# A change to a kernel

A Trainium2 kernel in raw Bass. Each change is traced through the code before it is run; then its result is given, and at the end why.

## The inputs

From the reference program:

~~~python
kernel_name = 'mk_macaron_d1_jaxref_r8_d56d55'
_drawn_inputs = setup_inputs
def setup_inputs(seed: int=0):
    np.random.seed(seed)
    _w = jnp.asarray
    def _L0_attn_setup():
        import jax, jax.numpy as jnp
        import numpy as np
        import math
        N_EMBD = 128
        N_HEAD = 16
        BLOCK_SIZE = 128
        B, T = (4, 128)
        key = jax.random.key(seed)
        ks = jax.random.split(key, 7)
        C = N_EMBD
        return {'x': jax.random.normal(ks[0], (B, T, C), dtype=jnp.float32), 'Wqk': jax.random.normal(ks[1], (C, 2 * C), dtype=jnp.float32) * 0.02, 'bqk': jnp.zeros((2 * C,), dtype=jnp.float32), 'Wgate': jax.random.normal(ks[2], (C, N_HEAD), dtype=jnp.float32) * 0.02, 'bgate': jnp.zeros((N_HEAD,), dtype=jnp.float32), 'Wproj': jax.random.normal(ks[3], (C, C), dtype=jnp.float32) * 0.02, 'bproj': jnp.zeros((C,), dtype=jnp.float32)}
    _L0_attn_in = _L0_attn_setup()
    def _L0_ffn_setup():
        import jax, jax.numpy as jnp
        import numpy as np
        B, T, D, E = (4, 128, 128, 8)
        HD = 4 * D
        key = jax.random.key(seed)
        k1, k2, k3, k4 = jax.random.split(key, 4)
        std = 0.5 * D ** (-0.5)
        bound = 3.0 ** 0.5 * std
        x = jax.random.normal(k1, (B, T, D), dtype=jnp.float32)
        router_w = jax.random.normal(k2, (E, D), dtype=jnp.float32) * 0.02
        expert_fc = jax.random.uniform(k3, (E, D, HD), dtype=jnp.float32, minval=-bound, maxval=bound)
        expert_proj = jax.random.normal(k4, (E, D, HD), dtype=jnp.float32) * 0.02
        return {'x': x, 'router_w': router_w, 'expert_fc': expert_fc, 'expert_proj': expert_proj}
    _L0_ffn_in = _L0_ffn_setup()
    _d = {'L0_attn_x': _L0_attn_in['x'], 'L0_attn_Wqk': _L0_attn_in['Wqk'], 'L0_attn_bqk': _L0_attn_in['bqk'], 'L0_attn_Wgate': _L0_attn_in['Wgate'], 'L0_attn_bgate': _L0_attn_in['bgate'], 'L0_attn_Wproj': _L0_attn_in['Wproj'], 'L0_attn_bproj': _L0_attn_in['bproj'], 'L0_ffn_router_w': _L0_ffn_in['router_w'], 'L0_ffn_expert_fc': _L0_ffn_in['expert_fc'], 'L0_ffn_expert_proj': _L0_ffn_in['expert_proj']}
    _x0 = _d['L0_attn_x']
    _d['L0_attn_x'] = jax.random.normal(jax.random.fold_in(jax.random.key(seed), 1), (8, 512, 128), dtype=_x0.dtype)
    del _x0
    return _d
def setup_inputs(seed=0):
    import zlib
    import numpy as np
    out = dict(_drawn_inputs(seed))
    spreads = {'L0_attn_bqk': (0.0, 0.8), 'L0_attn_bgate': (0.0, 0.8), 'L0_attn_bproj': (0.0, 0.1)}
    factors = {'L0_attn_Wqk': 8.0, 'L0_attn_Wgate': 8.0, 'L0_attn_Wproj': 8.0}
    for name, (base, spread) in spreads.items():
        noise = np.random.default_rng([zlib.crc32(name.encode()), seed]).standard_normal(out[name].shape)
        drawn = base * np.exp(spread * noise) if base else spread * noise
        out[name] = jnp.asarray(drawn.astype(out[name].dtype))
    for name, factor in factors.items():
        out[name] = (out[name] * factor).astype(out[name].dtype)
    return out
~~~

## The kernel

This version passes the check below. Parts that the changes do not touch are left out, as marked.

~~~python
import concourse.bass as bass
from concourse import mybir
from contextlib import ExitStack
B, T, C = 8, 512, 128
N_TILES = B * T // 128
N_HEADS, HEAD = 16, 8
WINDOWS = [max(4, 128 // 2 ** h) for h in range(N_HEADS)]
DENSE = 4
LIGHT = N_HEADS - DENSE
LC = LIGHT * HEAD
SHIFTS = 4
E, HID = 8, 512
KT = HID // 128
SEG = ((slice(0, 18), slice(18, N_TILES)), (slice(0, 20), slice(20, N_TILES)))
SEG_TILES = [[s.stop - s.start for s in segs] for segs in SEG]
MOST = max(max(n) for n in SEG_TILES) + 1
NB = 40
NBS = [[ns[0] + E, NB] for ns in SEG_TILES]
FULL = [ns[0] - (E - 1) for ns in SEG_TILES]
# ... lines 20 to 36 left out
ROW = 2 * C + 1
# ... lines 38 to 43 left out
BANK_COLS = [sum(128 + PREV[h] for h in (0, 1)), sum(128 + PREV[h] for h in (2, 3))]
# ... lines 45 to 47 left out
CONST = {"ident": 128, "below": 128, "first_of_ties": E, "block_no": max(max(n) for n in NBS), "full_blocks": MOST,
         "token": N_TILES, "head_scale": DENSE, "mask_first": DENSE * 128, "mask_rest": sum(BANK_COLS), "light_mask": LIGHT * 8}
# ... lines 50 to 53 left out
CONST_COLS = _at
SOON = CONST_AT["mask_first"][0]
def macaron(nc, x_in, w_qkg, b_qkg, w_q4, w_k4, b_q4, b_k4, w_proj, b_proj, w_router, w_fc, w_out, consts, out):
# ... lines 57 to 60 left out
    with ctx:
        def sb(name, shape, dt=f32):
            return ctx.enter_context(nc.sbuf_tensor(name, shape, dt))
        def sem(name):
            return ctx.enter_context(nc.semaphore(name))
        bank = [ctx.enter_context(nc.psum_tensor(f"bank{i}", [128, 512], f32)) for i in range(8)]
# ... lines 67 to 69 left out
        rows = sb("rows", [128, N_TILES, ROW])
        xn, x, token = rows[:, :, 0:C], rows[:, :, C:2 * C], rows[:, :, 2 * C]
        late = sb("late", [128, N_TILES * C + 2 * DENSE * 256])
        yg = late[:, 0:N_TILES * C].rearrange("p (n c) -> p n c", c=C)
        P = late[:, N_TILES * C:].rearrange("p (u s k) -> p u s k", u=2, k=128)
# ... lines 75 to 92 left out
        cst = sb("cst", [128, CONST_COLS])
        ones = sb("ones", [128, max(128, E * MOST)])
        identb = sb("identb", [128, 128], bf16)
        maskb = sb("maskb", [128, DENSE * 128 + sum(BANK_COLS)], bf16)
        def const(name):
            a, b = CONST_AT[name]
            return cst[:, a:b]
        ident = const("ident")
# ... lines 101 to 145 left out
        qkg = sb("qkg", [128, 2, 4, QKG])
        ks = sb("ks", [128, 2, SHIFTS, 4, LC])
        ks4 = sb("ks4", [128, 2, SHIFTS, 4, HEAD])
        prod = sb("prod", [128, SHIFTS, 4, LC])
        prod4 = sb("prod4", [128, SHIFTS, 4, HEAD])
        part = sb("part", [128, 4, LC, SHIFTS])
        part4 = sb("part4", [128, 4, HEAD, SHIFTS])
        sc = sb("sc", [128, 4, LIGHT, 8])
        scm = sb("scm", [128, 8 * 4 * LIGHT])
        pl = sb("pl", [128, 8 * 4 * LIGHT])
        pl4 = pl[:, :].rearrange("p (t h s) -> p t h s", s=8, t=4)
        osh = sb("osh", [128, 4, LC])
        nmax = sb("nmax", [128, 4, DENSE])
        PT = sb("PT", [128, 2, SLOTS, 128])
        v_side = sb("v_side", [128, 2, 3, (DENSE - 1) * HV])
        gl = sb("gl", [128, 4, N_HEADS])
        ge = sb("ge", [128, 2, 4, N_HEADS])
        gsum = sb("gsum", [128, 4])
        dg = sb("dg", [128, 4, N_HEADS])
        lmax, gmax, o4 = small["lmax"], small["gmax"], small["o4"]
        den = small["den"].rearrange("p (t h) -> p t h", t=4)
        rc = small["rc"].rearrange("p (t h) -> p t h", t=4)
        fac_l = small["fac_l"].rearrange("p (t h) -> p t h", t=4)
        fac_d = sb("fac_d", [128, 4, DENSE])
        gated = fcb[:, 0, :].rearrange("p (t c) -> p t c", t=4)
        gT = fcb[:, 1, :]
        rows_d = nc.dram_tensor("rows_d", [NB * 128, C], f32, kind="Internal")
        late_rows_d = nc.dram_tensor("late_rows_d", [NB * 128, ROW], f32, kind="Internal")
        y_d = nc.dram_tensor("y_d", [NB * 128, C], f32, kind="Internal")
        k_d = nc.dram_tensor("k_d", [PAD + B * T, LC], f32, kind="Internal")
        x_v = x_in.rearrange("b t c -> (b t) c").rearrange("(n p) c -> p n c", p=128)
        out_rows = out.rearrange("b t c -> (b t) c")
        x_in_s = [sem(f"x_loaded{n}") for n in range(len(X_IN))]
        const_s = sem("constants_loaded")
        late_const_s = sem("masks_loaded")
        route_w_s = sem("router_weights_loaded")
        ffn_w_s = sem("expert_weights_loaded")
        att_w_s = sem("attention_weights_loaded")
        cleared_s = sem("buffers_cleared")
        ones_s = sem("side_ones_set")
        zero_s = sem("dram_padding_zeroed")
        no_row_s = sem("row_without_token_ready")
        no_token_s = sem("rows_without_token_stored")
        xid_s = [sem(f"late_rows_loaded{n}") for n in range(5)]
        masks_s = sem("masks_cast")
        step_s = sem("vector_step")
        xres_s = sem("residual_updated")
        mean_s = sem("means_ready")
        cent_s = sem("rows_centred")
        sq_s = sem("squares_ready")
        var_s = sem("squares_summed")
        rstd_s = sem("spread_known")
        eps_s = sem("variance_ready")
        root_s = sem("inverse_root_ready")
        norm_s = sem("rows_normalised")
        rt_px_s = sem("route_rows_transposed")
        rt_T_s = sem("route_transposes_copied")
        logit_s = sem("logits_ready")
        read_s = sem("logits_read")
        hot_s = sem("expert_choice_ready")
        so_far_s = sem("running_counts_ready")
        centring_s = sem("centring_matrices_ready")
        wc_px_s = sem("router_weights_centred")
        wrc_s = sem("router_weights_copied")
        rank_s = sem("ranks_ready")
        slot_s = sem("slots_ready")
        expert_s = sem("block_experts_ready")
        scat_s = [sem(f"rows_scattered{n}") for n in range(2)]
        gath_s = [sem(f"outputs_gathered{n}") for n in range(B)]
        ld_s = sem("pair_loaded")
        st_s = [sem(f"block_stored{n}") for n in range(2)]
        px_s = sem("pair_transposed")
        xT_s = sem("pair_transpose_copied")
        h_s = sem("hidden_ready")
        r_s = sem("relu_ready")
        hT_s = sem("hidden_squared")
        py_s = sem("block_output_ready")
        y_s = sem("block_output_copied")
        bias_s = sem("output_bias_added")
        bq_s = sem("query_bias_scaled")
        xb_s = sem("batch_normalised")
        a_px_s = sem("batch_transposed")
        a_xT_s = sem("batch_transpose_copied")
        q_s = sem("dense_queries_ready")
        k_s = sem("dense_keys_ready")
        qkT_s = sem("dense_qk_copied")
        qkg_p_s = sem("qkg_ready")
        qkg_s = sem("qkg_biased")
        kw_s = sem("keys_written")
        ks_s = [sem(f"shifted_keys_loaded{n}") for n in range(2)]
        v_side_s = [sem(f"side_values_loaded{n}") for n in range(2)]
        s_s = sem("dense_scores_ready")
        nmax_s = sem("dense_max_ready")
        p_s = sem("dense_probs_ready")
        pt_s = sem("dense_probs_transposed")
        ptc_s = sem("dense_probs_copied")
        pv_s = sem("dense_outputs_ready")
        lprod_s = sem("light_products_ready")
        lsc_s = sem("light_scores_ready")
        lp_s = sem("light_probs_ready")
        lpart_s = sem("light_parts_ready")
        gl_s = sem("gate_logits_ready")
        ge_s = sem("gates_ready")
        gated_s = sem("gated_ready")
        gp_s = sem("gated_transposed")
        gT_s = sem("gated_copied")
        proj_s = sem("projection_ready")
        att_s = sem("attention_added")
        out_s = sem("output_stored")
        FILL = 8
        LATE = ((0, 8), (8, 2 * CROSS[1]), (2 * CROSS[1], 20), (20, 30), (30, NB))
        def placed(f, h):
            return sum(SEG_TILES[g][h] for g in range(f + 1))
        def probs_after(i, n):
            return 16 * i + 4 + 2 * n
        def by_expert(a, k):
            return a[:, 0:E * k].rearrange("p (e t) -> p e t", e=E)
        def batch(i):
            return slice(4 * i, 4 * i + 4)
        def squares_for(n):
            return early_sq if n < len(LN1) else sq
        def len_of(tiles):
            return tiles.stop - tiles.start
        def runs(lo, hi, alone):
            cuts = sorted({lo, hi, *(c for a in alone for c in (a, a + 1) if lo <= c <= hi)})
            return list(zip(cuts, cuts[1:]))
        def ahead(i, n, k):
            i, n = i + (n + k) // UNITS, (n + k) % UNITS
            return (i, n) if i < B else None
        def unit(n):
            if n == 0:
                return 0, [(h, h * 128, 128) for h in range(DENSE)]
            t, k = (n + 1) // 2, (n - 1) % 2
            return t, [(h, SCORE_AT[h][1], 128 + PREV[h]) for h in (2 * k, 2 * k + 1)]
        def slots(n):
            return range(1, DENSE + 1) if n == 0 else range(3) if n % 2 else range(3, SLOTS)
        block = ctx.enter_context(nc.Block())
        def normalise_batch(eng, i):
            eng.wait_ge(root_s, len(SEG[0]) + [4 * i < tiles.stop for tiles in LN2].index(True))
            if i:
                eng.wait_ge(a_px_s, i)
            eng.tensor_tensor(xb[:, :, :], xn[:, ds(i * 4, 4), :],
                              rstd[:, ds(i * 4, 4)].unsqueeze(2).to_broadcast([128, 4, C]), ALU.mult).then_inc(xb_s, 1)
        def light_products(eng, i, u):
            lq = qkg[:, u, :, LQ:LQ + LC]
            eng.wait_ge(ks_s[u], (i // 2 + 1) * 32 * SHIFTS)
            if i:
                eng.wait_ge(lsc_s, i)
            eng.tensor_tensor(prod4[:, :, :, :], ks4[:, u, :, :, :],
                              lq[:, :, 0:HEAD].unsqueeze(1).to_broadcast([128, SHIFTS, 4, HEAD]), ALU.mult)
            for s in range(SHIFTS):
                ins = eng.tensor_tensor(prod[:, s, :, :], ks[:, u, s, :, :], lq, ALU.mult)
            ins.then_inc(lprod_s, 1)
        def light_parts(eng, i, u):
            eng.wait_ge(lp_s, i + 1)
            eng.tensor_tensor(part4[:, :, :, :].rearrange("p t d s -> p s t d"), ks4[:, u, :, :, :],
                              pl4[:, :, 0, 0:SHIFTS].rearrange("p t s -> p s t").unsqueeze(3).to_broadcast(
                                  [128, SHIFTS, 4, HEAD]), ALU.mult)
            for s in range(SHIFTS):
                ins = eng.tensor_tensor(part[:, :, :, s].rearrange("p t (h d) -> p (t h) d", d=HEAD),
                                        ks[:, u, s, :, :].rearrange("p t (h d) -> p (t h) d", d=HEAD),
                                        pl4[:, :, :, SHIFTS + s].rearrange("p t h -> p (t h)").unsqueeze(2).to_broadcast(
                                            [128, 4 * LIGHT, HEAD]), ALU.mult)
            ins.then_inc(lpart_s, 1)
        def normalise(eng, f, r, tiles):
            eng.wait_ge(*r)
            for t in range(tiles.start, tiles.stop):
                ins = eng.tensor_scalar(xn[:, t, :], x[:, t, :], rowsum[:, t:t + 1], rstd[:, t:t + 1], ALU.add, ALU.mult)
            ins.then_inc(norm_s, 1)
        @block.sync
        def _(sp):
            for n, tiles in enumerate(X_IN):
                sp.dma_start(x[:, tiles, :], x_v[:, tiles, :]).then_inc(x_in_s[n], 16)
            sp.dma_start(cst[:, SOON:], consts[:, SOON:]).then_inc(late_const_s, 16)
            sp.wait_ge(cleared_s, 9)
            for k in range(2):
                sp.dma_start(rows_d[k * NP * 128:(k + 1) * NP * 128, :].rearrange("(p n) c -> p n c", p=128),
                             yg[:, 0:NP, :]).then_inc(zero_s, 16)
            sp.dma_start(k_d[0:PAD, :], yg[0:PAD, 0, 0:LC]).then_inc(zero_s, 16)
            sp.dma_start(fc[:, :, :], w_fc.rearrange("e d h -> d e h")).then_inc(ffn_w_s, 16)
            sp.dma_start(wo[:, :, :, :].rearrange("p e k d -> p (e k) d"),
                         w_out.rearrange("e (k p) d -> p (e k) d", p=128)).then_inc(ffn_w_s, 16)
            for dst, src in ((wqkg, w_qkg), (bqkg, b_qkg.to_broadcast([128, QKG - DENSE]))):
                sp.dma_start(dst[:, 0:DK], src[:, 0:DK]).then_inc(att_w_s, 16)
                sp.dma_start(dst[:, DK:LK].rearrange("p (h d) -> p h d", d=HV)[:, :, 0:HEAD],
                             src[:, LC:LC + DENSE * HEAD].rearrange("p (h d) -> p h d", d=HEAD)).then_inc(att_w_s, 16)
                sp.dma_start(dst[:, LK:QKG], src[:, LC + DENSE * HEAD:QKG - DENSE]).then_inc(att_w_s, 16)
            for dst, src in ((wq4, w_q4), (wk4, w_k4), (bq4, b_q4), (bk4, b_k4), (wproj, w_proj)):
                sp.dma_start(dst[:, :], src).then_inc(att_w_s, 16)
            sp.dma_start(bproj[:, :], b_proj.to_broadcast([128, C])).then_inc(att_w_s, 16)
            def load(f, j):
                src = late_rows_d[ds(j * 256, 256), 0:C] if f else rows_d[ds(j * 256, 256), :]
                sp.dma_start(xs[:, :, :], src.rearrange("(u p) c -> p u c", p=128)).then_inc(ld_s, 16)
            def load_late(f, k):
                if f:
                    a, b = LATE[k]
                    sp.dma_start(xid[:, a:b, :], late_rows_d[a * 128:b * 128, C:].rearrange("(n p) c -> p n c", p=128)
                                 ).then_inc(xid_s[k], 16)
            def store(f, j, v):
                if f:
                    return
                sp.wait_ge(y_s, 2 * j + v + 1)
                sp.dma_start(y_d[ds(j * 256 + v * 128, 128), :], ys[:, v, :]).then_inc(st_s[v], 16)
            def ffn(f):
                def step(j, first=False, last=False):
                    if not first:
                        store(f, j - 1, 1)
                    if not last:
                        sp.wait_ge(px_s, j + (NP * f + 2))
                        load(f, j + 2)
                    store(f, j, 0)
                sp.wait_ge(scat_s[0], 16 * placed(f, 0))
                load(f, 0)
                load_late(f, 0)
                sp.wait_ge(px_s, NP * f + 1)
                load(f, 1)
                load_late(f, 1)
                step(0, first=True)
                near = CROSS[f] - 2
                with sp.Fori(1, near) as j:
                    step(j)
                sp.wait_ge(scat_s[1], 16 * placed(f, 1))
                for k in range(3):
                    step(near + k)
                    load_late(f, 2 + k)
                with sp.Fori(near + 3, NP - 2) as j:
                    step(j)
                step(NP - 2, last=True)
                step(NP - 1, last=True)
                store(f, NP - 1, 1)
            def keys(i, u):
                sp.wait_ge(qkg_s, 2 * i + 2)
                sp.dma_start(k_d[ds(i * T + PAD, T), :].rearrange("(t p) c -> p t c", p=128),
                             qkg[:, u, :, LK:LK + LC]).then_inc(kw_s, 16)
                sp.wait_ge(kw_s, i * 16 + 16)
                for s in range(SHIFTS):
                    sp.dma_start(ks[:, u, s, :, :],
                                 k_d[ds(i * T + (PAD + s + 1 - SHIFTS), T), :].rearrange("(t p) c -> p t c", p=128)
                                 ).then_inc(ks_s[u], 16)
                for s in range(SHIFTS):
                    sp.dma_start(ks4[:, u, s, :, :],
                                 k_d[ds(i * T + (PAD + s + 1 - 2 * SHIFTS), T), 0:HEAD].rearrange(
                                     "(t p) c -> p t c", p=128)).then_inc(ks_s[u], 16)
                for h in range(1, DENSE):
                    sp.dma_start(v_side[SIDE[h]:SIDE[h] + PREV[h], u, :, (h - 1) * HV:(h - 1) * HV + HEAD],
                                 qkg[128 - PREV[h]:128, u, 0:3, DK + h * HV:DK + h * HV + HEAD]
                                 ).then_inc(v_side_s[u], 16)
            ffn(0)
            sp.wait_ge(zero_s, 48)
            sp.wait_ge(no_row_s, 1)
            for i in range(B):
                keys(i, i % 2)
                a, b = i * FILL, min((i + 1) * FILL, NB)
                if a < b:
                    sp.dma_start(late_rows_d[a * 128:b * 128, :].rearrange("(p n) c -> p n c", p=128),
                                 no_token.unsqueeze(1).to_broadcast([128, b - a, ROW])).then_inc(no_token_s, 16)
            ffn(1)
            sp.wait_ge(out_s, 16 * NB)
        @block.gpsimd
        def _(pool):
            pool.memset(ones[:, :], 1.0).then_inc(cleared_s, 1)
            pool.memset(minus_half[:, :], -0.5).then_inc(cleared_s, 1)
            for f in range(2):
                pool.memset(same[f][:, :, :], 1.0).then_inc(cleared_s, 1)
            pool.wait_ge(cleared_s, 4)
            for f in range(2):
                for h in range(2):
                    pool.memset(by_expert(same[f][:, h, :], SEG_TILES[f][h])[:, :, 0], 0.0).then_inc(cleared_s, 1)
            pool.memset(yg[:, 0:NP, :], 0.0).then_inc(cleared_s, 1)
            pool.memset(P[:, :, :, :], 0.0).then_inc(cleared_s, 1)
            pool.memset(v_side[:, :, :, :], 0.0).then_inc(cleared_s, 1)
            pool.memset(sc[:, :, :, :], -BIG).then_inc(cleared_s, 1)
            for w, last in ((wqkg, 0.0), (bqkg, 1.0)):
                pool.memset(w[:, DK:LK].rearrange("p (h d) -> p h d", d=HV)[:, :, HEAD:HV], last).then_inc(cleared_s, 1)
            pool.wait_ge(cleared_s, 14)
            for h in range(1, DENSE):
                if h > 1:
                    pool.wait_ge(ones_s, h - 1)
                pool.memset(v_side[SIDE[h]:SIDE[h] + PREV[h], :, :, h * HV - 1:h * HV], 1.0).then_inc(ones_s, 1)
            pool.wait_ge(ones_s, DENSE - 1)
            def scatter(f, h, tiles, steps):
                pool.wait_ge(norm_s, steps)
                pool.wait_ge(slot_s, 2 * f + h + 1)
                for t in range(tiles.start, tiles.stop):
                    pool.indirect_dma_start(
                        out=(late_rows_d if f else rows_d)[:, :],
                        out_offset=bass.IndirectOffsetOnAxis(ap=slot[:, t:t + 1].bitcast(u32), axis=0),
                        in_=rows[:, t, :] if f else xn[:, t, :], in_offset=None).then_inc(scat_s[h], 16)
            def put_out(blocks):
                for b in blocks:
                    pool.wait_ge(y_s, 2 * NP + b + 1)
                    pool.indirect_dma_start(
                        out=out_rows, out_offset=bass.IndirectOffsetOnAxis(ap=xid[:, b, C:C + 1].bitcast(u32), axis=0),
                        in_=xid[:, b, 0:C], in_offset=None, bounds_check=B * T - 1, oob_is_err=False).then_inc(out_s, 16)
            def gather(h, lo, hi):
                for v in range(2):
                    pool.wait_ge(st_s[v], 16 * (NBS[0][h] // 2))
                for t in range(lo, hi):
                    pool.indirect_dma_start(
                        out=yg[:, t, :], out_offset=None, in_=y_d[0:NBS[0][h] * 128, :],
                        in_offset=bass.IndirectOffsetOnAxis(ap=slot[:, t:t + 1].bitcast(u32), axis=0)
                    ).then_inc(gath_s[t // 4], 16)
            def squares(n, tiles):
                pool.wait_ge(cent_s, n + 1)
                pool.wait_ge(var_s, n)
                pool.tensor_tensor(sq[:, 0:len_of(tiles), :], xn[:, tiles, :], xn[:, tiles, :], ALU.mult).then_inc(sq_s, 1)
            def centre(tiles):
                pool.wait_ge(mean_s, 1)
                pool.tensor_tensor(xn[:, tiles, :], x[:, tiles, :],
                                   rowsum[:, tiles].unsqueeze(2).to_broadcast([128, len_of(tiles), C]), ALU.add
                                   ).then_inc(cent_s, 1)
            def add_output_bias(i):
                pool.wait_ge(att_w_s, 16 * 12)
                pool.wait_ge(cent_s, len(LN1) + 1 + [4 * i < tiles.stop for tiles in LN2].index(True))
                pool.tensor_tensor(x[:, batch(i), :], x[:, batch(i), :],
                                   bproj[:, :].unsqueeze(1).to_broadcast([128, 4, C]), ALU.add).then_inc(bias_s, 1)
            def roots(k, tiles):
                pool.wait_ge(eps_s, k)
                pool.tensor_tensor(rstd[:, tiles], var[:, tiles], minus_half[:, 0:len_of(tiles)], ALU.pow).then_inc(root_s, 1)
            def window(i):
                if i > 0:
                    light_products(pool, i, i % 2)
                if i in (0, 2):
                    roots(3 + i // 2, LN2[1 + i // 2])
                if i + 2 < B:
                    normalise_batch(pool, i + 2)
                if i == 1:
                    centre(LN2[2])
                    squares(6, LN2[2])
                if 3 <= i:
                    roots(2 + i, batch(i - 3))
                    normalise(pool, 1, (root_s, 2 + i), batch(i - 3))
                add_output_bias(i)
                if i + 1 < B:
                    light_parts(pool, i, i % 2)
            roots(1, SEG[0][0])
            pool.wait_ge(zero_s, 48)
            for k in range(3):
                scatter(0, 0, slice(6 * k, 6 * k + 6), k + 1)
            scatter(0, 1, SEG[0][1], 4)
            gather(0, 0, 14)
            roots(2, LN2[0])
            normalise_batch(pool, 0)
            gather(0, 14, SEG[0][0].stop)
            gather(1, SEG[0][1].start, N_TILES)
            for i in range(B):
                window(i)
            pool.wait_ge(no_token_s, 16 * -(-NB // FILL))
            scatter(1, 0, slice(0, 16), 8)
            scatter(1, 0, batch(4), 9)
            for i in range(5, B):
                roots(i + 5, batch(i))
                normalise(pool, 1, (root_s, i + 5), batch(i))
            scatter(1, 1, SEG[1][1], 12)
            put_out(range(NB))
        @block.scalar
        def _(act):
            act.dma_start(cst[:, 0:SOON], consts[:, 0:SOON]).then_inc(const_s, 16)
            act.dma_start(wr[:, :], w_router).then_inc(route_w_s, 16)
            act.preload_act_table(ACT.Exp)
            def normalise_rows(r, t0, t1):
                act.wait_ge(*r)
                for t in range(t0, t1):
                    ins = act.activation(xn[:, t, :], xn[:, t, :], ACT.Copy, scale=rstd[:, t:t + 1])
                ins.then_inc(norm_s, 1)
            def squares(n, tiles, at=0):
# ... lines 512 to 514 left out
                act.activation(squares_for(n)[:, at:at + len_of(tiles), :], xn[:, tiles, :], ACT.Square).then_inc(sq_s, 1)
# ... lines 516 to 596 left out
            def dense_probs(i, n):
# ... lines 598 to 601 left out
                rows = P[:, t % 2, :, :].rearrange("p s k -> p (s k)")
                for h, a0, w in heads:
                    s, to = bank[(n + i) % 2], 128 * (P_SLOT[h + 1] + 1)
                    if 1 < h and 128 < w:
                        side = 128 * P_SLOT[SLOTS - 1] + SIDE[h]
                        act.activation(rows[:, side:side + w - 128], s[:, a0:a0 + w - 128], ACT.Exp, bias=nmax[:, t, h:h + 1])
                        a0, w = a0 + w - 128, 128
                    act.activation(rows[:, to - w:to], s[:, a0:a0 + w], ACT.Exp, bias=nmax[:, t, h:h + 1]).then_inc(p_s, 1)
# ... lines 610 to 663 left out
            act.wait_ge(late_const_s, 16)
            act.activation(identb[:, :], ident, ACT.Copy).then_inc(masks_s, 1)
            a, b_ = CONST_AT["mask_first"][0], CONST_AT["mask_rest"][1]
            act.activation(maskb[:, :], cst[:, a:b_], ACT.Copy).then_inc(masks_s, 1)
# ... lines 668 to 670 left out
            ffn(0, {SEG_TILES[0][0] // 2 - 2: [lambda: act.wait_ge(expert_s, 2)]}, late_work=[lambda: squares(4, LN2[0])])
# ... lines 672 to 686 left out
            ffn(1, {
                    SEG_TILES[1][0] // 2 - 2: [lambda: act.wait_ge(expert_s, 4)]},
                before=[lambda: route_copy_batch(B - 1, 7), lambda: square_sums(14, batch(B - 1))])
        @block.vector
        def _(dve):
# ... lines 692 to 702 left out
            def centre(tiles, more=False):
                ins = nc.vector.scalar_tensor_tensor(xn[:, tiles, :], over_c(rowsum, tiles), -1.0 / C,
# ... lines 705 to 735 left out
            def find_best(f, h, b):
                k = SEG_TILES[f][h]
# ... lines 738 to 743 left out
            def choose_first(f, h):
                k = SEG_TILES[f][h]
# ... lines 746 to 759 left out
            def count_blocks(f, h, b):
                k = SEG_TILES[f][h]
# ... lines 762 to 783 left out
            def place_first(f, h, b):
                k = SEG_TILES[f][h]
# ... lines 786 to 790 left out
            def place_rest(f, h):
                k = SEG_TILES[f][h]
# ... lines 793 to 800 left out
            def place_blocks(f, h):
                a, b = (0, SEG_TILES[f][0]) if h == 0 else (SEG_TILES[f][0], NB)
# ... lines 803 to 985 left out
            nc.vector.tensor_scalar(centring, ident, -1.0 / C, None, ALU.add).then_inc(centring_s, 1)
# ... lines 987 to 1029 left out
            dve.wait_ge(late_const_s, 16)
            dve.wait_ge(cleared_s, 14)
            add_bias(0, 0)
            normalise_batch(nc.vector, 1)
            add_bias(0, 1)
            gate_logits(0)
            dense_max(0, 0)
            dense_max(0, 1)
            for i in range(B):
                for n in range(UNITS):
                    slot_of(i, n)
            gate(B - 1)
            half_attended(B - 1)
            row_sums(batch(B - 2))
            means(batch(B - 2))
            scaled_variance(12, batch(B - 3))
            attended(B - 1)
            half_attended(B)
            row_sums(batch(B - 1))
            means(batch(B - 1))
            scaled_variance(13, batch(B - 2))
            choose(1, 1, 4)
            scaled_variance(14, batch(B - 1))
            count_blocks(1, 1, 2)
            bases(1, 1)
            place_tokens(1, 1, 2)
            def late_loaded(k):
                return lambda: dve.wait_ge(xid_s[k], 16)
            ffn(1, {0: ([late_loaded(0)], ()), 1: ((), [lambda: place_blocks(1, 1)]),
                    **{LATE[k][0] // 2: ([late_loaded(k)], ()) for k in range(1, len(LATE))}})
        @block.tensor
        def _(pe):
            def route_turn(g, banks):
                pe.wait_ge(x_in_s[[RG * g < tiles.stop for tiles in X_IN].index(True)], 16)
                if g > 1:
                    pe.wait_ge(rt_T_s, g - 1)
                for k in range(RG):
                    mm = pe.transpose(bank[banks[g % 2]][:, k * 128:(k + 1) * 128], x[:, RG * g + k, :], ident)
                mm.then_inc(rt_px_s, 1)
            def route_logits(g, b):
                tiles = SEG[0][RG * g >= SEG[0][1].start]
                pe.wait_ge(rt_T_s, g + 1)
                for k in range(RG):
                    at = 512 - (tiles.stop - RG * g - k) * E
                    mm = pe.matmul(bank[b][:, at:at + E], rT[:, g % 2, k * 128:(k + 1) * 128], wrc[:, :], start=True, stop=True)
                mm.then_inc(logit_s, 1)
            def route_turn_batch(q, b):
                pe.wait_ge(att_s, q + 1)
                for t in range(4):
                    mm = pe.transpose(bank[b][:, t * 128:(t + 1) * 128], x[:, 4 * q + t, :], ident)
                mm.then_inc(rt_px_s, 1)
            def route_logits_batch(q):
                tiles = SEG[1][4 * q >= SEG[1][1].start]
                pe.wait_ge(rt_T_s, GROUPS + q + 1)
                for t in range(4):
                    at = 512 - (tiles.stop - 4 * q - t) * E
                    mm = pe.matmul(bank[4][:, at:at + E], rT[:, t // 2, t % 2 * 128:(t % 2 + 1) * 128], wrc[:, :],
                                   start=True, stop=True)
                mm.then_inc(logit_s, 1)
            def rank(f, h, b):
                pe.wait_ge(hot_s, 2 * f + h + 1)
                cols = SEG_TILES[f][h] * E
                k = SEG_TILES[f][h]
                pe.matmul(bank[b][:, 0:cols], rest[:, :], hot[:, 0:cols], start=True, stop=False)
                pe.wait_ge(so_far_s, 2 * f + h + 1)
# ... lines 1095 to 1100 stand in the diff
                    mm = pe.transpose(bank[5][:, v * 128:(v + 1) * 128], xs[:, v, :], ident)
                mm.then_inc(px_s, 1)
            def first_products(f, j, v, first=False):
                if v == 0 or first:
                    pe.wait_ge(xT_s, 2 * j + (2 * NP * f + v + 1))
                for k in range(KT):
                    mm = pe.matmul(bank[v][:, k * 128:(k + 1) * 128], fcb[:, v, k * 128:(k + 1) * 128], xT[:, v, :],
                                   start=True, stop=True)
                mm.then_inc(h_s, 1)
            def second_products(f, j, v):
                e = pe.value_load(expert[0:1, ds(2 * j + v, 1)], min_val=0, max_val=E - 1)
                pe.wait_ge(hT_s, 2 * j + (2 * NP * f + v + 1))
                for k in range(KT):
                    mm = pe.matmul(bank[OUT_BANK[f] + v][:, 0:128], hT[:, v, k, :], wo[:, ds(e, 1), k, :],
                                   start=(k == 0), stop=(k == KT - 1))
                mm.then_inc(py_s, 1)
            def ffn_step(f, j, first=False, last=False):
                first_products(f, j, 0)
                if first:
                    pe.wait_ge(xT_s, 2 * NP * f + 2)
                else:
                    second_products(f, j - 1, 1)
                if not last:
                    turn_rows(f, j + 1)
                first_products(f, j, 1, first)
                second_products(f, j, 0)
            def ffn(f, work):
                pe.wait_ge(ffn_w_s, 32)
                turn_rows(f, 0)
                ffn_step(f, 0, first=True)
                for lo, hi in runs(1, NP - 1, work):
                    for w in work.get(lo, ()):
                        w()
                    if hi > lo + 1:
                        with pe.Fori(lo, hi) as j:
                            ffn_step(f, j)
                    else:
                        ffn_step(f, lo)
                for w in work.get(NP - 1, ()):
                    w()
                ffn_step(f, NP - 1, last=True)
                second_products(f, NP - 1, 1)
            def turn_batch(i):
                pe.wait_ge(xb_s, i + 1)
                if i >= 3:
                    pe.wait_ge(gT_s, i - 2)
                for t in range(4):
                    mm = pe.transpose(bank[6][:, t * 128:(t + 1) * 128], xb[:, t, :], ident)
                mm.then_inc(a_px_s, 1)
            def dense_queries(i):
                pe.wait_ge(a_xT_s, i + 1)
                if i >= 3:
                    pe.wait_ge(rt_T_s, GROUPS + i - 2)
                pe.matmul(bank[7][:, :], wq4[:, :], xnT[:, i % 2, :], start=True, stop=True).then_inc(q_s, 1)
            def dense_keys(i):
                pe.matmul(bank[6][:, :], wk4[:, :], xnT[:, i % 2, :], start=True, stop=True).then_inc(k_s, 1)
            def project_tiles(i, k):
                if 2 * i + k:
                    pe.wait_ge(qkg_s, 2 * i + k)
                for v in range(2):
                    t = 2 * k + v
                    mm = pe.matmul(bank[5][:, v * QKG:(v + 1) * QKG], xnT[:, i % 2, t * 128:(t + 1) * 128], wqkg[:, :],
                                   start=True, stop=True)
                mm.then_inc(qkg_p_s, 1)
# ... lines 1165 to 1179 left out
            def turn_probs(i, n):
# ... lines 1181 to 1183 left out
                for c, k in enumerate(slots(n)):
                    mm = pe.transpose(bank[3][:, c * 128:(c + 1) * 128], P[:, (n + 1) // 2 % 2, P_SLOT[k], :], ident)
# ... lines 1186 to 1200 left out
                    pe.matmul(o(1, DENSE), PT[:, t % 2, SLOTS - 1, :], v_side[:, u, t - 1, :], start=True, stop=False)
                for h in range(1, DENSE):
                    mm = pe.matmul(o(h, h + 1), PT[:, t % 2, h + 1, :], v(t, h), start=(t == 0), stop=(t == 0 or h == DENSE - 1))
                mm.then_inc(pv_s, 1)
            def turn_gated(i):
                pe.wait_ge(gated_s, i + 1)
                pe.wait_ge(qkT_s, (DENSE + 1) * min(i + 3, B))
                if i == B - 2:
                    pe.wait_ge(slot_s, 3)
                for t in range(4):
                    mm = pe.transpose(bank[6][:, t * 128:(t + 1) * 128], gated[:, t, :], ident)
                mm.then_inc(gp_s, 1)
            def project(i):
                pe.wait_ge(gT_s, i + 1)
                for t in range(4):
                    mm = pe.matmul(bank[7][:, t * 128:(t + 1) * 128], gT[:, t * 128:(t + 1) * 128], wproj[:, :],
                                   start=True, stop=True)
                mm.then_inc(proj_s, 1)
            def slot_of(i, n):
                nxt = ahead(i, n, 2)
                if nxt:
                    scores(*nxt)
                if n == 0 and i:
                    outputs(i - 1, 3)
                if n == 5:
                    if i == 6:
                        pe.wait_ge(read_s, 3)
                    outputs(i, 2)
                turn_probs(i, n)
                if i + 1 < B:
                    if n == 0:
                        turn_batch(i + 1)
                    if n == 1:
                        dense_queries(i + 1)
                        project_tiles(i + 1, 0)
                    if n == 2:
                        dense_keys(i + 1)
                    if n == 3:
                        project_tiles(i + 1, 1)
                if i:
                    if n == 4:
                        turn_gated(i - 1)
                    if n == 5:
                        project(i - 1)
                if n in (2, 3):
                    outputs(i, n - 2)
                if i >= 2 and n == 0:
                    route_turn_batch(i - 2, 7)
                if i >= 2 and n == (3 if i == 6 else 4):
                    route_logits_batch(i - 2)
                if (i, n) == (6, 5):
                    rank(1, 0, 6)
            pe.wait_ge(const_s, 16)
            pe.wait_ge(route_w_s, 16)
            pe.wait_ge(centring_s, 1)
            pe.matmul(bank[2][:, 0:E], centring, wr[:, :], start=True, stop=True).then_inc(wc_px_s, 1)
            route_turn(0, (6, 7))
            pe.wait_ge(wrc_s, 1)
            pe.wait_ge(cleared_s, 8)
            for g in range(GROUPS):
                if g + 1 < GROUPS:
                    route_turn(g + 1, (6, 7))
                route_logits(g, 4 if RG * g < SEG[0][0].stop else 3)
                if g == 10:
# ... lines 1265 to 1270 stand in the diff
            pe.wait_ge(masks_s, 2)
            pe.wait_ge(ones_s, DENSE - 1)
            turn_batch(0)
            dense_queries(0)
            dense_keys(0)
            for k in range(2):
                project_tiles(0, k)
            scores(0, 0)
            scores(0, 1)
            pe.wait_ge(y_s, 2 * NP)
            for i in range(B):
# ... lines 1282 to 1287 stand in the diff
            route_turn_batch(B - 2, 3)
# ... lines 1289 to 1295 stand in the diff
    import concourse.bacc as bacc
    from concourse import mybir as mb
    from concourse.bass_utils import run_bass_kernel_spmd as run
    a = {k.split("_", 1)[1]: np.ascontiguousarray(v) for k, v in inputs.items()}
    wqk, bqk = a["attn_Wqk"], a["attn_bqk"]
    def spread_heads(w):
        z = np.zeros((w.shape[0], 32 - HEAD), w.dtype)
        return np.concatenate([p for h in range(DENSE) for p in (w[:, h * HEAD:(h + 1) * HEAD], z)], axis=1)
    p = np.arange(128)
    key = np.arange(-128, 128)
    lag = p[:, None] - key[None, :]
    off = [np.where((lag >= 0) & (lag < w), 0.0, -BIG) for w in WINDOWS[:DENSE]]
    o = np.arange(7, -1, -1)
    light = np.where(p[:, None, None] < o[None, :, None], -BIG, np.zeros((128, 8, LIGHT)))
    consts = {
        "ident": np.eye(128), "below": np.triu(np.ones((128, 128)), 1),
        "mask_first": np.concatenate([m[:, 128:] for m in off], axis=1),
        "mask_rest": np.concatenate([m[:, 128 - v:] for m, v in zip(off, PREV)], axis=1),
        "light_mask": light.reshape(128, -1),
        "first_of_ties": np.tile(np.arange(E, 0, -1), (128, 1)),
        "block_no": np.tile(np.arange(max(max(n) for n in NBS)), (128, 1)),
        "full_blocks": np.tile(128 * np.arange(MOST), (128, 1)),
        "token": p[:, None] + 128 * np.arange(N_TILES)[None, :],
        "head_scale": SCALE * (p[:, None] // 32 == np.arange(DENSE)[None, :]),
    }
    consts = np.concatenate([consts[n] for n in CONST], axis=1).astype(np.float32)
    no_bias = np.zeros(HEAD, bqk.dtype)
    b_q4 = np.concatenate([spread_heads(np.concatenate([bqk[h * HEAD:(h + 1) * HEAD] if g == h else no_bias
                                                        for g in range(DENSE)])[None, :]).reshape(128, 1)
                           for h in range(DENSE)], axis=1)
    arrays = {
        "x": a["attn_x"],
        "w_qkg": np.concatenate([wqk[:, DENSE * HEAD:], a["attn_Wgate"]], axis=1),
        "b_qkg": np.concatenate([bqk[DENSE * HEAD:], a["attn_bgate"]])[None, :],
        "w_q4": spread_heads(wqk[:, :C]), "w_k4": spread_heads(wqk[:, C:]),
        "b_q4": b_q4, "b_k4": spread_heads(bqk[None, C:]).reshape(128, 1),
        "w_proj": a["attn_Wproj"], "b_proj": a["attn_bproj"][None, :],
        "w_router": a["ffn_router_w"].T, "w_fc": a["ffn_expert_fc"],
        "w_out": a["ffn_expert_proj"].transpose(0, 2, 1), "consts": consts,
    }
    arrays = {k: np.ascontiguousarray(v) for k, v in arrays.items()}
    nc = bacc.Bacc("TRN2", target_bir_lowering=False, num_devices=1)
    args = [nc.dram_tensor(f"in_{n}", v.shape, mb.dt.from_np(v.dtype), kind="ExternalInput").ap() for n, v in arrays.items()]
    out = nc.dram_tensor("out_rows", (B, T, C), mb.dt.float32, kind="ExternalOutput").ap()
    macaron(nc, *args, out)
    r = run(nc, [{f"in_{n}": v for n, v in arrays.items()}], core_ids=[0])
    return r.results[0]["out_rows"]
~~~

## The check

Each version is built for the chip and then run in the instruction-level simulator with its race detector on. The run must end, and the outputs must be finite and agree with the reference within bounds. A version can fail by a data race, a semaphore race, a deadlock, NaN or inf, wrong values, a read of memory that it has not written, or a refusal by the build. The simulator fills memory that was never written with NaN and refuses most reads of bytes that still belong to an earlier tile.

## Change 1, to the kernel above

~~~diff
--- before.py
+++ after.py
@@ -1095,6 +1095,9 @@
                 pe.matmul(bank[b][:, 0:cols], ones[:, 0:128], so_far[:, 0:cols], start=False, stop=True)
                 pe.matmul(bank[b][:, cols:cols + E], ones[:, 0:128], by_expert(so_far, k)[:, :, k - 1],
                           start=True, stop=True).then_inc(rank_s, 1)
+            def keep_busy(n):
+                for k in range(n):
+                    pe.matmul(bank[0][:, :], ident, cst[:, 0:512], start=True, stop=True)
             def turn_rows(f, j):
                 pe.wait_ge(ld_s, (j + (NP * f + 1)) * 16)
                 for v in range(2):
@@ -1265,6 +1268,9 @@
                     pe.wait_ge(centring_s, 2)
                     rank(0, 0, 4)
             rank(0, 1, 3)
+            pe.wait_ge(late_const_s, 16)
+            pe.wait_ge(scat_s[0], 16 * 15)
+            keep_busy(5)
             ffn(0, {})
             pe.wait_ge(att_w_s, 16 * 12)
             pe.wait_ge(cleared_s, 14)
@@ -1282,6 +1288,7 @@
                 for n in range(UNITS):
                     slot_of(i, n)
             outputs(B - 1, 3)
+            keep_busy(3)
             turn_gated(B - 1)
             project(B - 1)
             pe.wait_ge(ptc_s, UNITS * B)
@@ -1289,7 +1296,9 @@
             route_logits_batch(B - 2)
             route_turn_batch(B - 1, 7)
             route_logits_batch(B - 1)
+            keep_busy(1)
             rank(1, 1, 2)
+            keep_busy(1)
             ffn(1, {})
 def kernel(**inputs):
     import numpy as np
~~~

### Trace

1. Diff by hunk.
 - Hunk 1 adds `keep_busy(n)`: n matmuls into `bank[0][:, :]`, stationary `ident`, moving `cst[:, 0:512]`, no increment.
 - Hunk 2, after `rank(0, 1, 3)`: PE waits `late_const_s` 16 and `scat_s[0]` 16*15, then five matmuls.
 - Hunk 3, after `outputs(B - 1, 3)`: three matmuls.
 - Hunk 4: one matmul on each side of `rank(1, 1, 2)`.

2. Operands. The bank is [128, 512] fp32, 2 KiB, and N = 512 fits one bank. Stationary and moving are SBUF fp32 with 128 partitions. Each matmul has `start=True, stop=True`, so no accumulation group is left open by it.

3. Are all 512 columns of `cst` written? The widths are 128+128+8+40+21+32+4 = 361 before `mask_first`, so `SOON` is 361 from the order of `CONST`. Columns 0:361 come from the ACT DMA under `const_s`, which PE has awaited with `pe.wait_ge(const_s, 16)`. Columns 361:512 come from `sp.dma_start(cst[:, SOON:], ...)`, a single DMA to `late_const_s`, awaited at its full 16. The read is covered. The masks hold 0 or -BIG, and the result is never consumed.

4. Bank 0 at hunk 2. Earlier printed PE work uses banks 2 (centring), 6 and 7 (route turns), 4 and 3 (logits, ranks). The next writer of bank 0 is `first_products(0, 0, 0)` on the same engine; the Trainium skill states that matmuls start and complete in program order. Its readers wait `h_s`, incremented later, so they see the real product.

5. Bank 0 at hunk 3. `s = bank[(n + i) % 2]`; units run n = 0..6, two for each of tiles 1 to 3 plus unit 0. For i = 7, n = 5 uses bank 0 and n = 6 uses bank 1. `turn_probs(7, 6)` transposes P written after ACT read (7, 6), and ACT is in order, so the read of (7, 5) precedes. Its wait line and `probs_after` use are partly left out, as is the output bank in `outputs`. `rank(1, 1, 2)` and the other visible assignments show no reader of bank 0 here. Hunk 4 lies before `ffn(1)`, whose first writer of bank 0 is again PE.

6. Can hunk 2 deadlock? `scatter(0, 0, ...)` on Pool needs `norm_s` 1..3, `slot_s` 1 and `zero_s` 48. The slot work follows `rank(0, 0, 4)`, already issued by PE before this point. Nothing printed makes these 18 scatters wait for PE's `ffn(0)`. Both semaphores reach their thresholds; this closes.

7. Which increments meet `scat_s[0] >= 240`? The loop `for k in range(3): scatter(0, 0, slice(6 * k, 6 * k + 6), k + 1)` issues t = 0..5, 6..11, 12..17. Each `indirect_dma_start` adds 16 to `scat_s[0]`: 18 DMAs, total 288. Between groups Pool waits only on `norm_s` and `slot_s`, never on `scat_s[0]`; t = 12..17 are issued with no wait between them that changes anything about completion.

8. Does the issue order fix which fifteen? The Trainium skill's DMA page says two DMAs on the same engine are not ordered and sixteen engines finish independently; with DMAs sharing a semaphore, an intermediate count can be filled by later DMAs' early increments. So 240 may be t = 0..14 complete, or fifteen others, or partial increments from all 18. The wait is at 15 of 18 with all 18 possibly in flight.

9. How do the other DMA counts behave? `sp.wait_ge(scat_s[0], 16 * placed(f, 0))` asks for 288, all of them. `zero_s` 48 is 3 of 3, `ffn_w_s` 32 is 2 of 2, `att_w_s` 192 is 12 of 12. `kw_s` is awaited after each DMA. `x_in_s`, `gath_s` and `xid_s` are split one semaphore per waited group. The Pool `cleared_s` prefixes come from engine instructions. Among the printed lines, only the new wait takes a partial count of unordered DMA increments.

10. Does it harm data? The matmuls after it read `cst` alone, and `turn_rows(0, 0)` still waits `ld_s`, whose load waits for 288. No wrong value follows. The check, however, counts a wait that different increments can meet as a failure in itself.

11. Weighing: bank 0, operands and progress appear sound on the printed lines. The 240 wait exists on every schedule and is met before `ffn(0)`. The forecast is a semaphore race on `scat_s[0]`, with the reservation that the detector may treat one Pool queue's increments as ordered.

Verdict before the run: it fails with a semaphore race (chance of passing: 35 in 100).

### Result

The version failed with a semaphore race.

~~~text
SemaphoreRace: PE (I-3544) waits for semaphore $142 rows_scattered0 >= 240, which can be met by Pool (I-409) (incremented it to 16), Pool (I-412) (incremented it to 32), Pool (I-415) (incremented it to 48), Pool (I-418) (incremented it to 64), Pool (I-421) (incremented it to 80), Pool (I-424) (incremented it to 96), Pool (I-429) (incremented it to 112), Pool (I-432) (incremented it to 128), Pool (I-435) (incremented it to 144), Pool (I-438) (incremented it to 160), Pool (I-441) (incremented it to 176), Pool (I-444) (incremented it to 192), Pool (I-449) (incremented it to 208), Pool (I-452) (incremented it to 224), Pool (I-455) (incremented it to 240) and also by Pool (I-418) (incremented it to 64), Pool (I-421) (incremented it to 80), Pool (I-424) (incremented it to 96), Pool (I-429) (incremented it to 112), Pool (I-432) (incremented it to 128), Pool (I-435) (incremented it to 144), Pool
~~~

## Trying a fix

Steps 7 and 8 found this fault: PE's wait for 240 on `rows_scattered0` can be met by I-409 to I-455, or by a set that starts at I-418; the message is cut there. The wait must count all 18 first-segment scatters, 288.

~~~diff
--- before.py
+++ after.py
@@ -1270,5 +1270,5 @@
             rank(0, 1, 3)
             pe.wait_ge(late_const_s, 16)
-            pe.wait_ge(scat_s[0], 16 * 15)
+            pe.wait_ge(scat_s[0], 16 * placed(0, 0))
             keep_busy(5)
             ffn(0, {})
~~~

At 288 every one of the 18 scatters must be complete, so no other set meets the count. The 20 scatters of the second pass follow `gather`, which waits for stores that depend on PE's `ffn(0)`, so they come after this wait. No deadlock is added: SP's first `load` already needs 288 before `turn_rows(0, 0)` can run. The remaining risk is a left-out reader of bank 0 beside the later `keep_busy` calls. Chance of passing: 88 in 100.

The patched version passed the check.

The run confirms that a wait for all 18 scatters leaves no other set that can meet it, and that nothing else in the change fails the check; the patched version was not run on a chip. The patch cures the fault and keeps every `keep_busy` call. It gives up the five matmuls' possible overlap with scatters that are still unfinished at a count of 240. The stores that `gather` waits for themselves wait for `y_s`, and its increments are not printed. Bank 0 beside the left-out lines passed too, but no run tested those hunks alone.

## Why change 1 failed

A wait on a shared DMA semaphore is sound only where one set of transfers can meet its count. The rule comes from the message, and the Trainium skill's DMA page supports it: engines finish independently, and a later DMA's early increments can fill a shared count. On the printed lines, `scat_s[0]` was waited for before the change only at 288 and 608, the full counts after the first and the second pass.

On a chip (not run) the early release would only shift the dummy matmuls in time: they read `ident` and `cst`, covered by `const_s` and `late_const_s`, and the row loads still wait for 288.

The trace in hindsight. Steps 7 and 8 decided the forecast, and both hold. Step 9's "only the new wait takes a partial count" is limited to printed lines, and there `gather(0, ...)` also waits for 16 * 13 of the 20 stores per side; what orders those stores through `y_s` is not fully printed, and the check accepts that wait. Steps 5 and 6 also leaned on left-out lines. The patched version keeps every `keep_busy` call and both PE waits, one of them at a higher count, so its pass settles bank 0, the `cst` read and the absence of deadlock for the simulator. Step 11's reservation about queue order is refuted by the message.

To carry over. When a wait is added on a DMA semaphore that already has other users, find every DMA that increments it and that the threshold does not count. Each of these must be ordered after the wait, or after the increments that the wait counts. Otherwise the threshold names no particular transfers, even from one issuing queue.
